# Bounded number of outstanding embedding gathers on the GpSimd queue of a raw-Bass DLRM tower kernel

A Trainium2 kernel in raw Bass, reviewed for correctness before it was run.

## The reference

~~~python
import numpy as np
import jax
import jax.numpy as jnp
def _softmax(x, axis=-1):
    return jax.nn.softmax(x, axis=axis)
def _gelu(x):
    return jax.nn.gelu(x, approximate=True)
def _silu(x):
    return jax.nn.silu(x)
def _sigmoid(x):
    return jax.nn.sigmoid(x)
def _layernorm(x, axis=-1, eps=1e-05):
    m = jnp.mean(x, axis=axis, keepdims=True)
    v = jnp.var(x, axis=axis, keepdims=True)
    return (x - m) / jnp.sqrt(v + eps)
def _scatter_add(tgt, idx, src, axis=0):
    return tgt.at[idx].add(src)
def _segment_sum(src, seg, n):
    return jax.ops.segment_sum(src, seg, n)
kernel_name = 'mk_dlrm_tower_d1_rec_r8_24e716'
def setup_inputs(seed: int=0):
    np.random.seed(seed)
    _w = jnp.asarray
    def _rec_inputs():
        import jax
        import jax.numpy as jnp
        _tk = jax.random.key(seed)
        ids = jnp.stack([jax.random.randint(jax.random.fold_in(_tk, 200 + f), (512,), 0, v, jnp.int32) for f, v in enumerate([12500, 1250, 1250, 1000, 12500, 125000, 1250, 12500, 1250, 1000, 1000, 1250, 12500, 12500, 1250, 1000, 1000, 1000, 1250, 12500, 1250, 1000, 12500, 12500, 1000, 1000])], axis=1)
        tbl_0 = 0.05 * jax.random.normal(jax.random.fold_in(_tk, 500 + 0), (12500, 128), jnp.float32)
        tbl_1 = 0.05 * jax.random.normal(jax.random.fold_in(_tk, 500 + 1), (1250, 128), jnp.float32)
        tbl_2 = 0.05 * jax.random.normal(jax.random.fold_in(_tk, 500 + 2), (1250, 128), jnp.float32)
        tbl_3 = 0.05 * jax.random.normal(jax.random.fold_in(_tk, 500 + 3), (1000, 128), jnp.float32)
        tbl_4 = 0.05 * jax.random.normal(jax.random.fold_in(_tk, 500 + 4), (12500, 128), jnp.float32)
        tbl_5 = 0.05 * jax.random.normal(jax.random.fold_in(_tk, 500 + 5), (125000, 128), jnp.float32)
        tbl_6 = 0.05 * jax.random.normal(jax.random.fold_in(_tk, 500 + 6), (1250, 128), jnp.float32)
        tbl_7 = 0.05 * jax.random.normal(jax.random.fold_in(_tk, 500 + 7), (12500, 128), jnp.float32)
        tbl_8 = 0.05 * jax.random.normal(jax.random.fold_in(_tk, 500 + 8), (1250, 128), jnp.float32)
        tbl_9 = 0.05 * jax.random.normal(jax.random.fold_in(_tk, 500 + 9), (1000, 128), jnp.float32)
        tbl_10 = 0.05 * jax.random.normal(jax.random.fold_in(_tk, 500 + 10), (1000, 128), jnp.float32)
        tbl_11 = 0.05 * jax.random.normal(jax.random.fold_in(_tk, 500 + 11), (1250, 128), jnp.float32)
        tbl_12 = 0.05 * jax.random.normal(jax.random.fold_in(_tk, 500 + 12), (12500, 128), jnp.float32)
        tbl_13 = 0.05 * jax.random.normal(jax.random.fold_in(_tk, 500 + 13), (12500, 128), jnp.float32)
        tbl_14 = 0.05 * jax.random.normal(jax.random.fold_in(_tk, 500 + 14), (1250, 128), jnp.float32)
        tbl_15 = 0.05 * jax.random.normal(jax.random.fold_in(_tk, 500 + 15), (1000, 128), jnp.float32)
        tbl_16 = 0.05 * jax.random.normal(jax.random.fold_in(_tk, 500 + 16), (1000, 128), jnp.float32)
        tbl_17 = 0.05 * jax.random.normal(jax.random.fold_in(_tk, 500 + 17), (1000, 128), jnp.float32)
        tbl_18 = 0.05 * jax.random.normal(jax.random.fold_in(_tk, 500 + 18), (1250, 128), jnp.float32)
        tbl_19 = 0.05 * jax.random.normal(jax.random.fold_in(_tk, 500 + 19), (12500, 128), jnp.float32)
        tbl_20 = 0.05 * jax.random.normal(jax.random.fold_in(_tk, 500 + 20), (1250, 128), jnp.float32)
        tbl_21 = 0.05 * jax.random.normal(jax.random.fold_in(_tk, 500 + 21), (1000, 128), jnp.float32)
        tbl_22 = 0.05 * jax.random.normal(jax.random.fold_in(_tk, 500 + 22), (12500, 128), jnp.float32)
        tbl_23 = 0.05 * jax.random.normal(jax.random.fold_in(_tk, 500 + 23), (12500, 128), jnp.float32)
        tbl_24 = 0.05 * jax.random.normal(jax.random.fold_in(_tk, 500 + 24), (1000, 128), jnp.float32)
        tbl_25 = 0.05 * jax.random.normal(jax.random.fold_in(_tk, 500 + 25), (1000, 128), jnp.float32)
        _rk = jax.random.fold_in(_tk, 7)
        r_dense_features = -0.000520686 + 1.00062 * jax.random.normal(jax.random.fold_in(_rk, 101), (512, 128), jnp.float32)
        W_top1 = 0.0405887 * jax.random.normal(jax.random.fold_in(_tk, 801), (607, 512), jnp.float32)
        W_top2 = 0.0441942 * jax.random.normal(jax.random.fold_in(_tk, 802), (512, 256), jnp.float32)
        W_top3 = 0.0625 * jax.random.normal(jax.random.fold_in(_tk, 803), (256, 1), jnp.float32)
        b_top1 = jnp.zeros((512,), jnp.float32)
        b_top2 = jnp.zeros((256,), jnp.float32)
        return (r_dense_features, ids, tbl_0, tbl_1, tbl_2, tbl_3, tbl_4, tbl_5, tbl_6, tbl_7, tbl_8, tbl_9, tbl_10, tbl_11, tbl_12, tbl_13, tbl_14, tbl_15, tbl_16, tbl_17, tbl_18, tbl_19, tbl_20, tbl_21, tbl_22, tbl_23, tbl_24, tbl_25, W_top1, b_top1, W_top2, b_top2, W_top3)
    r_dense_features, ids, tbl_0, tbl_1, tbl_2, tbl_3, tbl_4, tbl_5, tbl_6, tbl_7, tbl_8, tbl_9, tbl_10, tbl_11, tbl_12, tbl_13, tbl_14, tbl_15, tbl_16, tbl_17, tbl_18, tbl_19, tbl_20, tbl_21, tbl_22, tbl_23, tbl_24, tbl_25, W_top1, b_top1, W_top2, b_top2, W_top3 = _rec_inputs()
    def _L0_rec_setup():
        import jax, jax.numpy as jnp
        import numpy as np
        NUM_SPARSE = 26
        EMBED_DIM = 128
        BATCH = 2048
        key = jax.random.key(seed)
        k1, k2 = jax.random.split(key)
        dense_features = jax.random.normal(k1, (BATCH, EMBED_DIM), dtype=jnp.float32)
        sparse_features = jax.random.normal(k2, (BATCH, NUM_SPARSE, EMBED_DIM), dtype=jnp.float32)
        return {'dense_features': dense_features, 'sparse_features': sparse_features}
    _L0_rec_all = _L0_rec_setup()
    _L0_rec_in = {k: v for k, v in _L0_rec_all.items() if k in ()}
    del _L0_rec_all
    return {'r_dense_features': r_dense_features, 'ids': ids, 'tbl_0': tbl_0, 'tbl_1': tbl_1, 'tbl_2': tbl_2, 'tbl_3': tbl_3, 'tbl_4': tbl_4, 'tbl_5': tbl_5, 'tbl_6': tbl_6, 'tbl_7': tbl_7, 'tbl_8': tbl_8, 'tbl_9': tbl_9, 'tbl_10': tbl_10, 'tbl_11': tbl_11, 'tbl_12': tbl_12, 'tbl_13': tbl_13, 'tbl_14': tbl_14, 'tbl_15': tbl_15, 'tbl_16': tbl_16, 'tbl_17': tbl_17, 'tbl_18': tbl_18, 'tbl_19': tbl_19, 'tbl_20': tbl_20, 'tbl_21': tbl_21, 'tbl_22': tbl_22, 'tbl_23': tbl_23, 'tbl_24': tbl_24, 'tbl_25': tbl_25, 'W_top1': W_top1, 'b_top1': b_top1, 'W_top2': W_top2, 'b_top2': b_top2, 'W_top3': W_top3}
def reference(r_dense_features, ids, tbl_0, tbl_1, tbl_2, tbl_3, tbl_4, tbl_5, tbl_6, tbl_7, tbl_8, tbl_9, tbl_10, tbl_11, tbl_12, tbl_13, tbl_14, tbl_15, tbl_16, tbl_17, tbl_18, tbl_19, tbl_20, tbl_21, tbl_22, tbl_23, tbl_24, tbl_25, W_top1, b_top1, W_top2, b_top2, W_top3):
    import jax
    import jax.numpy as jnp
    def _L0_rec_ref(dense_features, sparse_features):
        import jax, jax.numpy as jnp
        import numpy as np
        NUM_SPARSE = 26
        EMBED_DIM = 128
        BATCH = 2048
        F = NUM_SPARSE + 1
        combined = jnp.concatenate([dense_features[:, None, :], sparse_features], axis=1)
        interactions = jnp.einsum('bfd,bgd->bfg', combined, combined)
        iu, ju = jnp.triu_indices(F, k=1)
        interactions_flat = interactions[:, iu, ju]
        return jnp.concatenate([dense_features, interactions_flat], axis=1)
    e = jnp.stack([tbl_0[ids[:, 0]], tbl_1[ids[:, 1]], tbl_2[ids[:, 2]], tbl_3[ids[:, 3]], tbl_4[ids[:, 4]], tbl_5[ids[:, 5]], tbl_6[ids[:, 6]], tbl_7[ids[:, 7]], tbl_8[ids[:, 8]], tbl_9[ids[:, 9]], tbl_10[ids[:, 10]], tbl_11[ids[:, 11]], tbl_12[ids[:, 12]], tbl_13[ids[:, 13]], tbl_14[ids[:, 14]], tbl_15[ids[:, 15]], tbl_16[ids[:, 16]], tbl_17[ids[:, 17]], tbl_18[ids[:, 18]], tbl_19[ids[:, 19]], tbl_20[ids[:, 20]], tbl_21[ids[:, 21]], tbl_22[ids[:, 22]], tbl_23[ids[:, 23]], tbl_24[ids[:, 24]], tbl_25[ids[:, 25]]], axis=1)
    z = _L0_rec_ref(r_dense_features, e)
    z = z.reshape(z.shape[0], -1)
    h = jnp.concatenate([z, r_dense_features], axis=1)
    h = jnp.maximum(h @ W_top1 + b_top1, 0.0)
    h = jnp.maximum(h @ W_top2 + b_top2, 0.0)
    y = h @ W_top3
    return y
_drawn_inputs = setup_inputs
def setup_inputs(seed=0):
    import zlib
    import numpy as np
    out = dict(_drawn_inputs(seed))
    spreads = {'b_top1': (0.0, 0.1), 'b_top2': (0.0, 0.1)}
    factors = {}
    for name, (base, spread) in spreads.items():
        noise = np.random.default_rng([zlib.crc32(name.encode()), seed]).standard_normal(out[name].shape)
        drawn = base * np.exp(spread * noise) if base else spread * noise
        out[name] = jnp.asarray(drawn.astype(out[name].dtype))
    for name, factor in factors.items():
        out[name] = (out[name] * factor).astype(out[name].dtype)
    return out
~~~

## The kernel before

This version passed the check below.

~~~python
from contextlib import ExitStack
import concourse.bass as bass
from concourse import mybir
F32 = mybir.dt.float32
F32R = mybir.dt.float32r
I32 = mybir.dt.int32
ALU = mybir.AluOpType
ACT = mybir.ActivationFunctionType
AX = mybir.AxisListType
P = 128
SLOTS = 32
ONEHOT = [10, 11, 16, 17, 18, 4]
DOTS_FROM = 20
GROUPS = [[[(0, 4)], [(19, 4)], [(23, 4)], [(4, 4)], [(12, 4)], [(8, 2)]],
          [[(0, 4)], [(19, 4)], [(23, 4)], [(5, 3)], [(12, 4)], [(8, 2)]]]
def features(group):
    return [f + k for f, n in group for k in range(n)]
ORDER = [
    "h h g0 h g1 h g2 h g3-5",
    "u0 h u1 g0 h g1 h g2 h g3 h g4-5",
    "u0-1 g0 h x0 l0:0 l1:0 g1 l2:0 l3:0 g2 e0 g3 d0-2:2 y0 x1 l0:1 l1:1 g4 d3-5:2 l2:1 g5 l3:1 e1",
    "u0-1 y1 p2 d0-5:3 g0 x2 l0:2 g1 l1:2 g2 l2:2 g3 l3:2 e2 g4 y2 g5",
    "u0-1 p3 x3 l0-3:3 e3 y3",
]
def half_of(m):
    n0 = len(ONEHOT) - 1
    return (0, m) if m < n0 else (1, m - n0)
def plan_steps():
    steps, hots = [], 0
    for t, line in enumerate(ORDER, -1):
        for word in line.split():
            kind, what = word[0], word[1:]
            what, _, tile = what.partition(":")
            first, _, last = what.partition("-")
            for n in range(int(first or 0), int(last or first or 0) + 1):
                if kind == "h":
                    steps.append(("hot", *half_of(hots)))
                    hots += 1
                else:
                    steps.append({"g": ("group", t + 1, n), "u": ("gram", t, n),
                                  "l": ("l1", int(tile or 0), n), "e": ("end", n), "y": ("y", n),
                                  "d": ("dot", int(tile or 0), n), "p": ("pairs", n), "x": ("x", n)}[kind])
    return steps
def dlrm_tower(nc, dense, ids, tables, w1, b1, w2, b2, w3, out):
    B, D = dense.shape
    NF = len(tables) + 1
    N1, N2 = w2.shape
    T = B // P
    HT = T // 2
    HB = HT * P
    NCOL = NF - 1
    NQ = (NCOL + 3) // 4
    GB = 4
    UG = 16
    GT = 2
    UB = GB * UG
    NU = P // UB
    GC = GT * NCOL
    BK = 512
    BG = UG // 2
    assert BG * GC <= BK
    NOHS = (len(ONEHOT) - 1, len(ONEHOT))
    R8 = 8
    RP = tables[ONEHOT[0] - 1].shape[0] // R8
    NG = len(GROUPS[0])
    NPAIR = NF * (NF - 1) // 2
    ACT_ONLY = 1
    ND = 2
    ACT_CHUNKS = (2, 4, 7)
    OHB = 16
    RAW = 2
    gathered = [f for g in GROUPS[0] for f in features(g) if f]
    assert D == P and N1 == BK and sorted(gathered + ONEHOT[:-1]) == list(range(1, NF))
    assert all(tables[f - 1].shape[0] == R8 * RP for f in ONEHOT) and w1.shape[0] == 2 * D + NPAIR
    assert {f for g in GROUPS[1] for f in features(g) if f} == set(gathered) - set(ONEHOT)
    steps = plan_steps()
    banked = [s for s in steps if s[0] in ("hot", "group", "pairs")]
    def bank_of(s):
        return banked.index(s) % 2
    def stored_by_act(s):
        return s[0] != "group" or s[1] >= 1 or s[2] not in (0, 2)
    def stored_count(s):
        return sum(stored_by_act(b) == stored_by_act(s) for b in banked[:banked.index(s) + 1])
    def pair_row(i):
        return D + i * NF - i * (i + 1) // 2
    NB = N1 // P
    SPREAD = tables[ONEHOT[0] - 1].shape[0] // R8 // 16 * 16
    KF = 4
    FOLDED_ONES = 3 * P // 4 + NF - 1 - 4 * KF
    def folds():
        for r in range(4):
            at = P // 4 * r
            k, top = KF, 4 * KF + 1
            if r == 0:
                yield k, k + 1, at + top, NF - top, KF - 1, at
                yield k + 1, k + 2, at + top + 4, NF - top - 4, KF - 2, at
            else:
                yield k, k + 2, at + top, NF - top, KF - 2, at
            if 4 * (KF + 2) + r < NCOL:
                yield k + 2, k + 3, at + top + 8, NF - top - 8, KF - 3, at
    def fold_to(i):
        for k0, k1, src, _, to, at in folds():
            if k0 <= i // 4 < k1 and src // 32 == i % 4:
                return to + i // 4 - k0, at + 32 * (i % 4) + i + 1 - src
    assert all(m <= 4 * (to + k - k0) + at // 32 + 1 for k0, k1, _, m, to, at in folds() for k in range(k0, k1))
    PACKS = len(list(folds())) + 1
    NDOT = NF - 1 - DOTS_FROM
    PARTS = []
    for first, n in ((0, NDOT // 2), (NDOT // 2, NDOT - NDOT // 2)):
        PARTS.append((first, n, sum(NDOT - i for i in range(first, first + n)), P // 4 * len(PARTS)))
    ONES_AT = PARTS[1][3] + PARTS[1][2]
    NPD = ONES_AT + 1
    assert DOTS_FROM == 4 * KF + 4 and PARTS[0][2] <= 4 * KF + 1 and NPD - PARTS[1][3] <= 4 * KF + 2
    dot_rows = gathered.index(DOTS_FROM)
    assert gathered[dot_rows:dot_rows + NDOT + 1] == list(range(DOTS_FROM, NF))
    def dot_at(i):
        first, _, _, at = PARTS[i >= PARTS[1][0]]
        return at + sum(NDOT - k for k in range(first, i))
    def dots_done(t, i, a):
        def parts(m):
            return -(-(NDOT - m) // (NDOT // 2))
        return (t - ND) * sum(map(parts, range(NDOT))) + sum(map(parts, range(i))) + a // (NDOT // 2)
    def act_stores(t, q):
        return q >= (0, 2, 2, 2)[t]
    def act_builds(h, c):
        return h == 0 and c in ACT_CHUNKS
    def chunks_built(h, n, c, on_act):
        return sum(act_builds(a, k) == on_act
                   for a in range(h + 1) for m in range(NOHS[0] if a < h else n + 1)
                   for k in range(R8 if (a, m) != (h, n) else c + 1))
    def next_hot(s):
        m = s[1] * NOHS[0] + s[2] + 1
        return half_of(m) if m < sum(NOHS) else None
    def groups_of(t):
        return GROUPS[t // HT]
    def chunk_no(h, n, c):
        return (h * NOHS[0] + n) * R8 + c
    with ExitStack() as ctx:
        def sb(name, shape, dt=F32):
            return ctx.enter_context(nc.sbuf_tensor(name, shape, dt))
        def sem(name):
            return ctx.enter_context(nc.semaphore(name))
        ids_i = sb("ids_i", [P, T, NF - 1], I32)
        ids_f = sb("ids_f", [P, T, NF - 1])
        ids_t = sb("ids_t", [NF - 1, B], F32R)
        x_rows = sb("x_rows", [P, T, D])
        rows = sb("rows", [P, 2, len(gathered), D])
        emb_t = sb("emb_t", [P, T, P, SLOTS])
        z = sb("z", [P, 2, NQ, P])
        w_pair = sb("w_pair", [P, KF + 1, N1])
        w_fold = sb("w_fold", [P, KF, N1])
        prod = sb("prod", [P, NDOT // 2, D])
        dots = sb("dots", [P, 2, NPD])
        w_x = sb("w_x", [P, N1])
        w_2 = sb("w_2", [P, N1 // P, N2])
        w_3 = sb("w_3", [P, N2 // P])
        b_2 = sb("b_2", [P, N2 // P])
        zeros = sb("zeros", [P, 1])
        ident = sb("ident", [P, P])
        ident_r = sb("ident_r", [NF - 1, NF - 1], F32R)
        row_i = sb("row_i", [P, R8], I32)
        row_no = sb("row_no", [P, R8])
        neg_row = sb("neg_row", [P, R8])
        tab = sb("tab", [P, RAW, R8, D])
        tab_hi = sb("tab_hi", [P, NOHS[1], R8, D], F32R)
        tab_lo = sb("tab_lo", [P, NOHS[1], R8, D], F32R)
        hot = sb("hot", [P, OHB, HB], F32R)
        away = sb("away", [P, 2, HB])
        h1_t = sb("h1_t", [P, 2, NB, P])
        w_xb = h1_t[:, 1].rearrange("p c b -> p (c b)")
        h2_t = sb("h2_t", [P, N2 // P, P])
        y = sb("y", [1, P, T])
        ps = ctx.enter_context(nc.psum_tensor("ps", [P, 8, BK], F32))
        ROT, GRAM, H = 0, 2, 6
        IDV, IDA = (2, 6), 4
        ids_in = sem("ids_in")
        x_in = sem("x_in")
        tab_in = [sem(f"tab_in{n}") for n in range(NOHS[1])]
        w_pair_in = sem("w_pair_in")
        w_fold_in = sem("w_fold_in")
        folded = [sem(f"folded{t}") for t in range(ND)]
        w_x_in = sem("w_x_in")
        w_2_in = sem("w_2_in")
        small_in = sem("small_in")
        rows_in = [[sem(f"rows_in{t}_{g}") for g in range(NG)] for t in range(T)]
        y_out = sem("y_out")
        zeros_ready = sem("zeros_ready")
        w_pair_zeroed = sem("w_pair_zeroed")
        ident_zeroed = sem("ident_zeroed")
        ident_ready = sem("ident_ready")
        row_i_ready = sem("row_i_ready")
        row_no_ready = sem("row_no_ready")
        pads_ready = sem("pads_ready")
        ids_f_ready = sem("ids_f_ready")
        ids_t_ps = sem("ids_t_ps")
        ids_t_ready = sem("ids_t_ready")
        w_x_ready = sem("w_x_ready")
        ids_bc_dve = sem("ids_bc_dve")
        ids_bc_act = sem("ids_bc_act")
        hi_ready = sem("hi_ready")
        lo_ready = sem("lo_ready")
        hot_dve = sem("hot_dve")
        away_ready = sem("away_ready")
        hot_act = sem("hot_act")
        hot_used = sem("hot_used")
        group_ps = sem("group_ps")
        stored_dve = sem("stored_dve")
        stored_act = sem("stored_act")
        gram_ps = sem("gram_ps")
        z_dve = sem("z_dve")
        z_act = sem("z_act")
        prod_ready = sem("prod_ready")
        dots_ready = sem("dots_ready")
        dots_ps = sem("dots_ps")
        l1_ps = sem("l1_ps")
        h1_ready = sem("h1_ready")
        l2_ps = sem("l2_ps")
        h2_act = sem("h2_act")
        h2_dve = sem("h2_dve")
        y_ps = sem("y_ps")
        y_ready = sem("y_ready")
        def wait_stored(eng, s):
            eng.wait_ge(stored_act if stored_by_act(s) else stored_dve, stored_count(s))
        def wait_z(eng, units):
            eng.wait_ge(z_act, units)
            if units > ACT_ONLY * NU:
                eng.wait_ge(z_dve, units - ACT_ONLY * NU)
        def wait_z_free(eng, t):
            eng.wait_ge(l1_ps, (t - 1) * NB)
        def z_copies(t, u):
            bank = GRAM + 2 * (u % 2)
            for q in range(GB):
                for r in range(4):
                    cols = NCOL if t < ND else DOTS_FROM
                    nq = len(range(r, cols, 4))
                    own = q % GT * NCOL
                    src = ps[32 * q:32 * q + SLOTS, bank:bank + 2, 0:BG * GC].rearrange(
                        "p k (g c) -> p k g c", g=BG)[:, :, :, own + r:own + cols:4]
                    dst = z[32 * r:32 * r + SLOTS, t % 2, 0:nq, u * UB:(u + 1) * UB].rearrange(
                        "p n (k g b) -> p k g b n", k=2, b=GB)[:, :, :, q, :]
                    yield q, src, dst
        def h2_ps(m):
            return ps[:, H + m, BK - N2:BK - N2 + P]
        Y_PS = ps[:, H, BK - P:BK]
        def block_ps(c):
            return ps[:, H + c % 2, c // 2 * P:(c // 2 + 1) * P]
        def group_copies(s):
            _, t, g = s
            m = 0
            for f0, n in groups_of(t)[g]:
                yield (emb_t[:, t, :, f0:f0 + n],
                       ps[:, ROT + bank_of(s), m * P:(m + n) * P].rearrange("p (f b) -> p b f", f=n))
                m += n
        block = ctx.enter_context(nc.Block())
        @block.sync
        def _(sp):
            sp.dma_start(ids_i[:], ids.rearrange("(p t) f -> p t f", p=P)).then_inc(ids_in, 16)
            def load_table(n):
                if n >= RAW:
                    sp.wait_ge(lo_ready, n - RAW + 1)
                f = ONEHOT[n]
                lines = tables[f - 1].rearrange("(p c) d -> p c d", c=R8)
                for p0, p1 in ((0, SPREAD), (SPREAD, RP)):
                    sp.dma_start(tab[p0:p1, n % RAW], lines[p0:p1]).then_inc(tab_in[n], 16)
            for n in range(NOHS[0]):
                load_table(n)
            sp.dma_start(w_x[:], w1[0:D, :]).then_inc(w_x_in, 16)
            sp.dma_start(w_xb, w1[D + NPAIR:, :]).then_inc(w_x_in, 16)
            sp.dma_start(w_2[:], w2.rearrange("(c p) n -> p c n", p=P)).then_inc(w_2_in, 16)
            with nc.allow_non_contiguous_dma(reason="two short columns"):
                sp.dma_start(b_2[:], b2.rearrange("(m p) -> p m", p=P)).then_inc(small_in, 16)
                sp.dma_start(w_3[:], w3.rearrange("(m p) a -> p (m a)", p=P)).then_inc(small_in, 16)
            sp.wait_ge(w_pair_zeroed, 1)
            for i in range(DOTS_FROM):
                at = 32 * (i % 4)
                sp.dma_start(w_pair[at + i + 1:at + NF, i // 4, :],
                             w1[pair_row(i):pair_row(i) + NF - 1 - i, :]).then_inc(w_pair_in, 16)
            for first, _, n, at in PARTS:
                w0 = pair_row(DOTS_FROM + first)
                sp.dma_start(w_pair[at:at + n, KF, :], w1[w0:w0 + n, :]).then_inc(w_pair_in, 16)
            sp.dma_start(w_pair[ONES_AT:NPD, KF, :], b1.rearrange("(a n) -> a n", a=1)).then_inc(w_pair_in, 16)
            load_table(NOHS[0])
            sp.wait_ge(w_pair_in, 16 * (DOTS_FROM + 3))
            sp.dma_start(w_fold[:], w_pair[:, 0:KF, :]).then_inc(w_fold_in, 16)
            sp.wait_ge(w_fold_in, 16)
            for i in range(4 * KF, NCOL):
                k, at = fold_to(i)
                sp.dma_start(w_fold[at:at + NF - 1 - i, k, :],
                             w1[pair_row(i):pair_row(i) + NF - 1 - i, :]).then_inc(w_fold_in, 16)
            sp.dma_start(w_fold[FOLDED_ONES:FOLDED_ONES + 1, KF - 1, :], b1.rearrange("(a n) -> a n", a=1)).then_inc(w_fold_in, 16)
            for t in range(ND):
                wait_z(sp, (t + 1) * NU)
                for k0, k1, src, m, to, at in folds():
                    sp.dma_start(z[at:at + m, t % 2, to:to + k1 - k0, :],
                                 z[src:src + m, t % 2, k0:k1, :]).then_inc(folded[t], 16)
                at = 32 * (NCOL % 4)
                sp.dma_start(z[FOLDED_ONES:FOLDED_ONES + 1, t % 2, KF - 1, :],
                             z[at:at + 1, t % 2, NQ - 1, :]).then_inc(folded[t], 16)
            sp.wait_ge(y_ready, T)
            sp.dma_start(out.rearrange("b a -> a b"), y[:].rearrange("a p t -> a (p t)")).then_inc(y_out, 16)
            sp.wait_ge(y_out, 16)
        @block.gpsimd
        def _(pool):
            nc.gpsimd.memset(ident[:], 0.0).then_inc(ident_zeroed, 1)
            nc.gpsimd.iota(row_i[:], pattern=[[1, R8]], base=0, channel_multiplier=R8).then_inc(row_i_ready, 1)
            pool.wait_ge(ident_zeroed, 1)
            nc.gpsimd.affine_select(out=ident[:], in_=ident[:], compare_op=ALU.not_equal, fill=1.0, base=0,
                                    pattern=[[-1, P]], channel_multiplier=1).then_inc(ident_ready, 1)
            pool.wait_ge(ids_in, 16)
            for t in range(T):
                if t >= 2:
                    pool.wait_ge(group_ps, (t - 1) * NG)
                for g, group in enumerate(groups_of(t)):
                    for f in features(group):
                        if f:
                            pool.indirect_dma_start(
                                out=rows[:, t % 2, gathered.index(f), :], out_offset=None, in_=tables[f - 1],
                                in_offset=bass.IndirectOffsetOnAxis(ids_i[:, t, f - 1:f], 0),
                            ).then_inc(rows_in[t][g], 16)
        @block.scalar
        def _(act):
            act.dma_start(x_rows[:], dense.rearrange("(p t) d -> p t d", p=P)).then_inc(x_in, 16)
            act.wait_ge(zeros_ready, 1)
            nc.scalar.copy(w_pair[:].rearrange("p k n -> p (k n)"),
                           zeros[:].to_broadcast([P, (KF + 1) * N1])).then_inc(w_pair_zeroed, 1)
            def split_hi(n):
                act.wait_ge(tab_in[n], 32)
                nc.scalar.copy(tab_hi[0:RP, n], tab[0:RP, n % RAW]).then_inc(hi_ready, 1)
            def build_hots(h, n):
                act.wait_ge(ids_bc_act, n + 1)
                def one_hot(c):
                    a = chunks_built(h, n, c, True)
                    act.wait_ge(away_ready, a)
                    k = chunk_no(h, n, c)
                    if k >= OHB:
                        act.wait_ge(hot_used, k - OHB + 1)
                    nc.scalar.activation(hot[0:RP, k % OHB], away[0:RP, a % 2], ACT.Relu, bias=1.0,
                                         scale=-1.0).then_inc(hot_act, 1)
                for m, c in enumerate(ACT_CHUNKS):
                    a = chunks_built(h, n, c, True)
                    if a == 1:
                        act.wait_ge(row_no_ready, 1)
                    if a > 2:
                        act.wait_ge(hot_act, a - 2)
                    nc.scalar.activation(away[0:RP, a % 2], ps[0:RP, IDA + n % 2, 0:HB], ACT.Abs,
                                         bias=neg_row[0:RP, c:c + 1]).then_inc(away_ready, 1)
                    if m:
                        one_hot(ACT_CHUNKS[m - 1])
                one_hot(ACT_CHUNKS[-1])
            def store_hot(s):
                _, h, n = s
                act.wait_ge(hot_used, chunk_no(h, n, R8 - 1) + 1)
                nc.scalar.copy(emb_t[:, h * HT:(h + 1) * HT, :, ONEHOT[n]],
                               ps[:, ROT + bank_of(s), 0:HB].rearrange("p (t b) -> p t b", t=HT)).then_inc(stored_act, 1)
            split_hi(0)
            build_hots(0, 0)
            split_hi(1)
            for s in steps:
                if s[0] == "hot":
                    ahead = next_hot(s)
                    if ahead and ahead[0] == 0:
                        build_hots(*ahead)
                        if ahead[1] + 1 < NOHS[0]:
                            split_hi(ahead[1] + 1)
                    if s == ("hot", 1, 2):
                        split_hi(NOHS[0])
                    store_hot(s)
                if s[0] == "group" and stored_by_act(s):
                    act.wait_ge(group_ps, s[1] * NG + s[2] + 1)
                    copies = list(group_copies(s))
                    for dst, src in copies[:-1]:
                        nc.scalar.copy(dst, src)
                    nc.scalar.copy(*copies[-1]).then_inc(stored_act, 1)
                elif s[0] == "gram":
                    _, t, u = s
                    act.wait_ge(gram_ps, t * NU + u + 1)
                    if u == 0 and t >= 2:
                        wait_z_free(act, t)
                    last = None
                    for q, src, dst in z_copies(t, u):
                        if act_stores(t, q):
                            last = nc.scalar.copy(dst, src)
                    last.then_inc(z_act, 1)
                elif s[0] == "pairs":
                    t = s[1]
                    act.wait_ge(dots_ps, t - ND + 1)
                    wait_z(act, (t + 1) * NU)
                    for _, _, n, at in PARTS:
                        n += at + n == ONES_AT
                        last = nc.scalar.copy(z[at:at + n, t % 2, KF, :], ps[at:at + n, ROT + bank_of(s), 0:P])
                    last.then_inc(stored_act, 1)
                elif s[0] == "l1":
                    _, t, c = s
                    if c == 0 and t >= 2:
                        act.wait_ge(l2_ps, 2 * (t - 1))
                    act.wait_ge(l1_ps, t * NB + c + 1)
                    nc.scalar.activation(h1_t[:, t % 2, c], block_ps(c), ACT.Relu).then_inc(h1_ready, 1)
                elif s[0] == "end":
                    t = s[1]
                    if t == 0:
                        act.wait_ge(small_in, 32)
                    act.wait_ge(l2_ps, 2 * t + 1)
                    if t >= 1:
                        act.wait_ge(y_ps, t)
                    nc.scalar.activation(h2_t[:, 0], h2_ps(0), ACT.Relu, bias=b_2[:, 0:1]).then_inc(h2_act, 1)
                elif s[0] == "y":
                    t = s[1]
                    act.wait_ge(y_ps, t + 1)
                    nc.scalar.copy(y[:, :, t], Y_PS[0:1]).then_inc(y_ready, 1)
        @block.vector
        def _(dve):
            nc.vector.memset(zeros[:], 0.0).then_inc(zeros_ready, 1)
            nc.vector.memset(emb_t[:, 0:HT, :, NF:], 0.0)
            dve.wait_ge(ids_in, 16)
            nc.vector.tensor_copy(ids_f[:], ids_i[:]).then_inc(ids_f_ready, 1)
            dve.wait_ge(ident_ready, 1)
            nc.vector.tensor_copy(ident_r[:], ident[0:NF - 1, 0:NF - 1])
            dve.wait_ge(row_i_ready, 1)
            nc.vector.tensor_scalar(neg_row[:], row_i[:], -1.0, None, ALU.mult)
            nc.vector.tensor_copy(row_no[:], row_i[:]).then_inc(row_no_ready, 1)
            dve.wait_ge(ids_t_ps, 1)
            nc.vector.tensor_copy(ids_t[:], ps[0:NF - 1, IDV[1], :]).then_inc(ids_t_ready, 1)
            dve.wait_ge(row_no_ready, 1)
            def split_lo(n):
                dve.wait_ge(hi_ready, n + 1)
                nc.vector.tensor_tensor(tab_lo[0:RP, n], tab[0:RP, n % RAW], tab_hi[0:RP, n].bitcast(F32),
                                        ALU.subtract).then_inc(lo_ready, 1)
            def build_hots(h, n):
                dve.wait_ge(ids_bc_dve, h * NOHS[0] + n + 1)
                for c in range(R8):
                    if h == 0 and c == 3:
                        split_lo(n)
                    if not act_builds(h, c):
                        k = chunk_no(h, n, c)
                        if k >= OHB:
                            dve.wait_ge(hot_used, k - OHB + 1)
                        nc.vector.tensor_scalar(hot[0:RP, k % OHB], ps[0:RP, IDV[h] + n % 2, 0:HB], row_no[0:RP, c:c + 1],
                                                None, ALU.is_equal).then_inc(hot_dve, 1)
            build_hots(0, 0)
            nc.vector.memset(emb_t[:, HT:, :, NF:], 0.0)
            nc.vector.memset(dots[:, :, PARTS[0][2]:PARTS[1][3]], 0.0)
            nc.vector.memset(dots[:, :, ONES_AT:], 1.0)
            at = 32 * (NCOL % 4)
            nc.vector.memset(z[at:at + 1, :, NQ - 1, :], 1.0).then_inc(pads_ready, 1)
            for s in steps:
                if s[0] == "hot":
                    if s == ("hot", 1, 3):
                        split_lo(NOHS[0])
                    if next_hot(s):
                        build_hots(*next_hot(s))
                elif s[0] == "group" and not stored_by_act(s):
                    dve.wait_ge(group_ps, s[1] * NG + s[2] + 1)
                    copies = list(group_copies(s))
                    for dst, src in copies[:-1]:
                        nc.vector.tensor_copy(dst, src)
                    nc.vector.tensor_copy(*copies[-1]).then_inc(stored_dve, 1)
                elif s[0] == "gram":
                    _, t, u = s
                    if (t, u) == (0, 0):
                        dve.wait_ge(w_x_in, 32)
                        nc.vector.tensor_tensor(w_x[:], w_x[:], w_xb, ALU.add).then_inc(w_x_ready, 1)
                    if t < ACT_ONLY:
                        continue
                    dve.wait_ge(gram_ps, t * NU + u + 1)
                    if u == 0 and t >= 2:
                        wait_z_free(dve, t)
                    mine = [(dst, src) for q, src, dst in z_copies(t, u) if not act_stores(t, q)]
                    for dst, src in mine[:-1]:
                        nc.vector.tensor_copy(dst, src)
                    nc.vector.tensor_copy(*mine[-1]).then_inc(z_dve, 1)
                elif s[0] == "dot":
                    _, t, i = s
                    if i == 0:
                        for g, group in enumerate(groups_of(t)):
                            if max(features(group)) >= DOTS_FROM:
                                dve.wait_ge(rows_in[t][g], 16 * len(features(group)))
                    left = rows[:, t % 2, dot_rows + i:dot_rows + i + 1, :]
                    for a in range(0, NDOT - i, NDOT // 2):
                        n = min(NDOT // 2, NDOT - i - a)
                        if dots_done(t, i, a):
                            dve.wait_ge(dots_ready, dots_done(t, i, a))
                        right = dot_rows + i + 1 + a
                        nc.vector.tensor_tensor(prod[:, 0:n], left.to_broadcast([P, n, D]), rows[:, t % 2, right:right + n, :],
                                                ALU.mult).then_inc(prod_ready, 1)
                        dve.wait_ge(prod_ready, dots_done(t, i, a) + 1)
                        at = dot_at(i) + a
                        nc.vector.tensor_reduce(out=dots[:, t % 2, at:at + n], in_=prod[:, 0:n],
                                                axis=AX.X, op=ALU.add).then_inc(dots_ready, 1)
                elif s[0] == "end":
                    t = s[1]
                    if t == 0:
                        dve.wait_ge(small_in, 32)
                    dve.wait_ge(l2_ps, 2 * t + 2)
                    if t >= 1:
                        dve.wait_ge(y_ps, t)
                    nc.vector.tensor_scalar(h2_t[:, 1], h2_ps(1), b_2[:, 1:2], 0.0, ALU.add, ALU.max).then_inc(h2_dve, 1)
        @block.tensor
        def _(pe):
            pe.wait_ge(ids_f_ready, 1)
            pe.wait_ge(ident_ready, 1)
            for t in range(T):
                last = nc.tensor.transpose(ps[0:NF - 1, IDV[1], t * P:(t + 1) * P], ids_f[:, t], ident[:])
            last.then_inc(ids_t_ps, 1)
            def broadcast_ids(h, n):
                f = ONEHOT[n] - 1
                picks = ident_r[:, f:f + 1].to_broadcast([NF - 1, P])
                if n >= 2:
                    pe.wait_ge(hot_dve, chunks_built(h, n - 2, R8 - 1, False))
                    if h == 0:
                        pe.wait_ge(hot_act, chunks_built(0, n - 2, R8 - 1, True))
                cols = ids_t[:, h * HB:(h + 1) * HB]
                nc.tensor.matmul(ps[:, IDV[h] + n % 2, 0:HB], picks, cols, start=True, stop=True).then_inc(ids_bc_dve, 1)
                if h == 0:
                    nc.tensor.matmul(ps[:, IDA + n % 2, 0:HB], picks, cols, start=True, stop=True).then_inc(ids_bc_act, 1)
            def wait_bank(s):
                k = banked.index(s)
                if k >= 2:
                    wait_stored(pe, banked[k - 2])
            def x_part(t, c):
                if t * NB + c >= 2:
                    pe.wait_ge(h1_ready, t * NB + c - 1)
                nc.tensor.matmul(block_ps(c), w_x[:, c * P:(c + 1) * P], emb_t[:, t, :, 0], start=True, stop=False)
            pe.wait_ge(ids_t_ready, 1)
            broadcast_ids(0, 0)
            broadcast_ids(0, 1)
            for s in steps:
                if s[0] == "hot":
                    _, h, n = s
                    wait_bank(s)
                    if h == 0 or n == NOHS[0]:
                        pe.wait_ge(hi_ready, n + 1)
                    bank = ps[:, ROT + bank_of(s), 0:HB]
                    for c in range(R8):
                        on_act = act_builds(h, c)
                        pe.wait_ge(hot_act if on_act else hot_dve, chunks_built(h, n, c, on_act))
                        one_hot = hot[0:RP, chunk_no(h, n, c) % OHB]
                        nc.tensor.matmul(bank, tab_hi[0:RP, n, c], one_hot, start=c == 0, stop=False)
                        if (h == 0 or n == NOHS[0]) and c == 0:
                            pe.wait_ge(lo_ready, n + 1)
                        nc.tensor.matmul(bank, tab_lo[0:RP, n, c], one_hot,
                                         start=False, stop=c == R8 - 1).then_inc(hot_used, 1)
                    m = h * NOHS[0] + n + 2
                    if m < sum(NOHS):
                        broadcast_ids(*half_of(m))
                elif s[0] == "group":
                    _, t, g = s
                    feats = features(groups_of(t)[g])
                    if 0 in feats:
                        pe.wait_ge(x_in, 16)
                    pe.wait_ge(rows_in[t][g], 16 * (len(feats) - (0 in feats)))
                    wait_bank(s)
                    for m, f in enumerate(feats):
                        src = rows[:, t % 2, gathered.index(f), :] if f else x_rows[:, t]
                        last = nc.tensor.transpose(ps[:, ROT + bank_of(s), m * P:(m + 1) * P], src, ident[:])
                    last.then_inc(group_ps, 1)
                elif s[0] == "gram":
                    _, t, u = s
                    if u == 0:
                        if t == 0:
                            pe.wait_ge(pads_ready, 1)
                        for b in [("group", t, g) for g in range(NG)] + [("hot", t // HT, NOHS[t // HT] - 1)]:
                            wait_stored(pe, b)
                        if t == 0:
                            pe.wait_ge(hot_dve, chunks_built(0, NOHS[0] - 1, R8 - 1, False))
                            pe.wait_ge(hot_act, chunks_built(0, NOHS[0] - 1, R8 - 1, True))
                    k = t * NU + u
                    if k >= 2:
                        wait_z(pe, k - 1)
                    for g in range(UG):
                        bank, col = GRAM + 2 * (u % 2) + g // BG, g % BG * GC
                        for q in range(0, GB, GT):
                            b0 = u * UB + g * GB + q
                            last = nc.tensor.matmul(ps[32 * q:32 * (q + GT), bank, col:col + GC],
                                                    emb_t[:, t, b0:b0 + GT, :].rearrange("p b f -> p (b f)"),
                                                    emb_t[:, t, b0:b0 + GT, 0:NCOL], start=True, stop=True)
                    last.then_inc(gram_ps, 1)
                elif s[0] == "pairs":
                    t = s[1]
                    pe.wait_ge(dots_ready, dots_done(t + 1, 0, 0))
                    wait_bank(s)
                    nc.tensor.transpose(ps[0:NPD, ROT + bank_of(s), 0:P], dots[:, t % 2], ident[:]).then_inc(dots_ps, 1)
                elif s[0] == "x":
                    t = s[1]
                    if t == 0:
                        pe.wait_ge(hot_dve, chunks_built(1, NOHS[1] - 1, R8 - 1, False))
                        pe.wait_ge(w_x_ready, 1)
                        pe.wait_ge(w_fold_in, 16 * (NCOL - 4 * KF + 2))
                    if t == ND:
                        pe.wait_ge(w_pair_in, 16 * (DOTS_FROM + 3))
                    if t >= 1:
                        pe.wait_ge(y_ready, t)
                    x_part(t, 1)
                    x_part(t, 0)
                elif s[0] == "l1":
                    _, t, c = s
                    cols = slice(c * P, (c + 1) * P)
                    if c >= 2:
                        x_part(t, c)
                    elif c == 0 and t < ND:
                        pe.wait_ge(folded[t], 16 * PACKS)
                    elif c == 0:
                        wait_z(pe, (t + 1) * NU)
                    weights, nk = (w_fold, KF) if t < ND else (w_pair, KF + 1)
                    for k in range(nk):
                        if (c, k) == (0, KF):
                            wait_stored(pe, ("pairs", t))
                        last = nc.tensor.matmul(block_ps(c), weights[:, k, cols], z[:, t % 2, k, :],
                                                start=False, stop=k == nk - 1)
                    last.then_inc(l1_ps, 1)
                elif s[0] == "end":
                    t = s[1]
                    if t == 0:
                        pe.wait_ge(w_2_in, 16)
                    for m in range(N2 // P):
                        for c in range(NB):
                            if m == 0:
                                pe.wait_ge(h1_ready, t * NB + max(c + 1, NB - 1))
                            last = nc.tensor.matmul(h2_ps(m), w_2[:, c, m * P:(m + 1) * P], h1_t[:, t % 2, c],
                                                    start=c == 0, stop=c == NB - 1)
                        last.then_inc(l2_ps, 1)
                elif s[0] == "y":
                    t = s[1]
                    if t == 0:
                        pe.wait_ge(small_in, 32)
                    pe.wait_ge(h2_act, t + 1)
                    nc.tensor.matmul(Y_PS, w_3[:, 0:1].to_broadcast([P, P]), h2_t[:, 0], start=True, stop=False)
                    pe.wait_ge(h2_dve, t + 1)
                    nc.tensor.matmul(Y_PS, w_3[:, 1:2].to_broadcast([P, P]), h2_t[:, 1], start=False, stop=True).then_inc(y_ps, 1)
def kernel(**inputs):
    import numpy as _np
    import concourse.bacc as _bacc
    from concourse import mybir as _mybir
    from concourse.bass_utils import run_bass_kernel_spmd as _run
    nc = _bacc.Bacc("TRN2", target_bir_lowering=False, num_devices=1)
    arrays, aps = {}, {}
    tables = [f"tbl_{n}" for n in range(26)]
    for name in ["r_dense_features", "ids", *tables, "W_top1", "b_top1", "W_top2", "b_top2", "W_top3"]:
        a = _np.ascontiguousarray(inputs[name])
        arrays[f"in_{name}_dram"] = a
        aps[name] = nc.dram_tensor(f"in_{name}_dram", a.shape, _mybir.dt.from_np(a.dtype), kind="ExternalInput").ap()
    out = nc.dram_tensor("out_dram", (inputs["r_dense_features"].shape[0], 1), F32, kind="ExternalOutput").ap()
    dlrm_tower(nc, aps["r_dense_features"], aps["ids"], [aps[n] for n in tables], aps["W_top1"], aps["b_top1"],
               aps["W_top2"], aps["b_top2"], aps["W_top3"], out)
    r = _run(nc, [arrays], core_ids=[0])
    return r.results[0]["out_dram"]
~~~

## The change

The kernel gathers embedding rows for four batch tiles with indirect DMAs issued from GpSimd, which until now were issued as fast as the queue would take them. The change keeps at most `FLIGHT = 2` gathers outstanding. A list `landed` records tile, group and ordinal of each gather, and before a new issue GpSimd waits on the group semaphore of the gather two places back. The data that consumers read, and the counts they wait for, stay as they were.

~~~diff
--- before.py
+++ after.py
@@ -68,8 +68,9 @@
     ND = 2
     ACT_CHUNKS = (2, 4, 7)
     OHB = 16
     RAW = 2
+    FLIGHT = 2
     gathered = [f for g in GROUPS[0] for f in features(g) if f]
     assert D == P and N1 == BK and sorted(gathered + ONEHOT[:-1]) == list(range(1, NF))
     assert all(tables[f - 1].shape[0] == R8 * RP for f in ONEHOT) and w1.shape[0] == 2 * D + NPAIR
     assert {f for g in GROUPS[1] for f in features(g) if f} == set(gathered) - set(ONEHOT)
@@ -306,18 +307,23 @@
             pool.wait_ge(ident_zeroed, 1)
             nc.gpsimd.affine_select(out=ident[:], in_=ident[:], compare_op=ALU.not_equal, fill=1.0, base=0,
                                     pattern=[[-1, P]], channel_multiplier=1).then_inc(ident_ready, 1)
             pool.wait_ge(ids_in, 16)
+            landed = []
             for t in range(T):
                 if t >= 2:
                     pool.wait_ge(group_ps, (t - 1) * NG)
                 for g, group in enumerate(groups_of(t)):
-                    for f in features(group):
-                        if f:
-                            pool.indirect_dma_start(
-                                out=rows[:, t % 2, gathered.index(f), :], out_offset=None, in_=tables[f - 1],
-                                in_offset=bass.IndirectOffsetOnAxis(ids_i[:, t, f - 1:f], 0),
-                            ).then_inc(rows_in[t][g], 16)
+                    fetched = [f for f in features(group) if f]
+                    for n, f in enumerate(fetched):
+                        if len(landed) >= FLIGHT:
+                            t0, g0, n0 = landed[-FLIGHT]
+                            pool.wait_ge(rows_in[t0][g0], 16 * n0)
+                        pool.indirect_dma_start(
+                            out=rows[:, t % 2, gathered.index(f), :], out_offset=None, in_=tables[f - 1],
+                            in_offset=bass.IndirectOffsetOnAxis(ids_i[:, t, f - 1:f], 0),
+                        ).then_inc(rows_in[t][g], 16)
+                        landed.append((t, g, n + 1))
         @block.scalar
         def _(act):
             act.dma_start(x_rows[:], dense.rearrange("(p t) d -> p t d", p=P)).then_inc(x_in, 16)
             act.wait_ge(zeros_ready, 1)
~~~

## The check

The check is the build for the chip, then a run in the instruction-level simulator with its race detector on. The run must end, and the outputs must be finite and agree with the reference within bounds. The ways it can end:

A. it passes
B. a data race: two accesses to the same memory (SBUF, PSUM or DRAM) that nothing orders, a PSUM bank conflict among them
C. a semaphore race: a wait that different increments can meet, or an increment or clear that is not ordered with a wait and can change what the wait sees
D. deadlock or hang: instructions wait on each other for ever, whether the build finds the cycle, the simulator stops, or the run times out
E. NaN or inf turns up in an output or on the way
F. wrong values: finite, but they differ from the reference by more than the check allows
G. a read of memory that was never written or still holds another tile's data, or an access out of bounds
H. the build refuses the kernel: no space, an operand or instruction that the hardware rules do not allow, or a check of the builder such as low-precision accumulation
I. the chip stops the program with an error

## The review, before the run

Only the Pool stream changes, so the questions are what its new waits mean, whether they can block for ever, and whether they disturb the consumers of `rows`.

**Consumers of `rows`: safe.** PE waits `pe.wait_ge(rows_in[t][g], 16 * (len(feats) - (0 in feats)))`, which is the full count of the group. DVE waits `16 * len(features(group))` on groups with features of 20 and above, none of which holds feature 0, so those are also full counts. Each gather still increments its group's semaphore by 16, once.

**Reuse of `rows`: safe.** Slot `t % 2` is rewritten at t = 2 and 3 behind `pool.wait_ge(group_ps, (t - 1) * NG)`. The DVE dots read only tiles 2 and 3, and their slots are not overwritten afterwards.

**Deadlock: none found.** Each new wait names a gather already issued earlier in the same Pool stream. Such a gather needs nothing further from Pool to finish. `group_ps` for tiles 0 and 1 depends on gathers already issued. The values are reachable: `n0` never exceeds the number of gathers issued on that semaphore.

**Indices: safe.** `fetched` drops feature 0 as before. `landed[-FLIGHT]` is read only once two entries exist. `gathered.index(f)` and the offsets column `ids_i[:, t, f - 1:f]` are unchanged. No shape, dtype or arithmetic changes, so neither values nor build legality are affected.

**The new waits on `rows_in`: the doubtful place.** The semaphore belongs to a group, not to a gather, and two gathers may be outstanding.

- At t = 0, g = 0, `fetched` is [1, 2, 3]. Gathers of features 1 and 2 are issued with no wait, and both increment `rows_in[0][0]`.
- Before feature 3, `landed[-2]` is (0, 0, 1), so Pool runs `pool.wait_ge(rows_in[0][0], 16)`.
- At that moment up to 32 increments are outstanding on this semaphore. Sixteen can come from the first gather, from the second, or eight from each.

The Trainium skill, "DMA: Bandwidth & Descriptors", says the engines of a DMA post their increments independently, that completion is not FIFO per issuing engine, and that a count of 16·k on a shared semaphore can pass before DMA k has landed. Issue from one queue therefore does not repair this.

The pattern repeats. A wait is ambiguous whenever the last two issued gathers share a group. With 3, 4, 4, 4, 4, 2 gathers in tiles 0 and 1, and 3, 4, 4, 3, 4, 2 in tiles 2 and 3, there are 82 gathers, 80 waits, and 57 ambiguous ones. Only waits that cross a group boundary with the earlier group complete, such as `rows_in[0][0] >= 48`, are well defined.

The physical harm is small, since the wait only throttles and no data is read on its strength. A race detector that checks semaphores does not need harmed data, though. It needs a wait that different increments can meet, and this is one.

The rest of the kernel avoids the pattern. `tab_in` is one semaphore per table, `folded` one per tile, and `w_pair_in`, `w_x_in` and `small_in` are waited for at their full counts. The wait `sp.wait_ge(w_fold_in, 16)` comes while only one DMA has been issued on that semaphore. The earlier pass is thus no evidence that partial counts are tolerated.

Least trust: `pool.wait_ge(rows_in[t0][g0], 16 * n0)`, first met before the third gather. The main way to pass is a detector that treats gathers from one Pool queue as completing in order. A semaphore per flight slot, or one outstanding gather per semaphore, would remove the doubt.

Chances: A 22%, B 2%, C 71%, D 2%, E 0.5%, F 0.5%, G 0.5%, H 1%, I 0.5%.

Forecast: C

## The result

The version failed with a semaphore race.

~~~text
SemaphoreRace: Pool (I-151) waits for semaphore $115 rows_in0_0 >= 16, which can be met by Pool (I-145) (incremented it to 16) and also by Pool (I-148) (incremented it to 32): on hardware the wait may pass after either.
~~~

## The repair

A later version passed the same check. Against the failing version:

~~~diff
--- before.py
+++ after.py
@@ -69,7 +69,6 @@
     ACT_CHUNKS = (2, 4, 7)
     OHB = 16
     RAW = 2
-    FLIGHT = 2
     gathered = [f for g in GROUPS[0] for f in features(g) if f]
     assert D == P and N1 == BK and sorted(gathered + ONEHOT[:-1]) == list(range(1, NF))
     assert all(tables[f - 1].shape[0] == R8 * RP for f in ONEHOT) and w1.shape[0] == 2 * D + NPAIR
@@ -308,21 +307,20 @@
             nc.gpsimd.affine_select(out=ident[:], in_=ident[:], compare_op=ALU.not_equal, fill=1.0, base=0,
                                     pattern=[[-1, P]], channel_multiplier=1).then_inc(ident_ready, 1)
             pool.wait_ge(ids_in, 16)
-            landed = []
             for t in range(T):
                 if t >= 2:
                     pool.wait_ge(group_ps, (t - 1) * NG)
                 for g, group in enumerate(groups_of(t)):
                     fetched = [f for f in features(group) if f]
                     for n, f in enumerate(fetched):
-                        if len(landed) >= FLIGHT:
-                            t0, g0, n0 = landed[-FLIGHT]
-                            pool.wait_ge(rows_in[t0][g0], 16 * n0)
+                        if n == 1 and g:
+                            pool.wait_ge(rows_in[t][g - 1], 16 * sum(a > 0 for a in features(groups_of(t)[g - 1])))
+                        elif n == 1 and t:
+                            pool.wait_ge(rows_in[t - 1][NG - 1], 16 * len(features(groups_of(t - 1)[NG - 1])))
                         pool.indirect_dma_start(
                             out=rows[:, t % 2, gathered.index(f), :], out_offset=None, in_=tables[f - 1],
                             in_offset=bass.IndirectOffsetOnAxis(ids_i[:, t, f - 1:f], 0),
                         ).then_inc(rows_in[t][g], 16)
-                        landed.append((t, g, n + 1))
         @block.scalar
         def _(act):
             act.dma_start(x_rows[:], dense.rearrange("(p t) d -> p t d", p=P)).then_inc(x_in, 16)
~~~

## Which parts matter

Each of these was run through the same check:

- only the part of the repair at lines 318 to 320 (from `if len(landed) >= FLIGHT:`) of the failing version: passed the check
- only the part of the repair at lines 325 to 325 (from `landed.append((t, g, n + 1))`) of the failing version: passed the check

## Why

The fault is the pair of lines `t0, g0, n0 = landed[-FLIGHT]` and `pool.wait_ge(rows_in[t0][g0], 16 * n0)`. They wait for a partial count on a semaphore that belongs to a whole group, while a later gather on the same semaphore is already outstanding.

At t = 0, g = 0 the first group has features 0 to 3, so `fetched` is [1, 2, 3].

- The gather of feature 1 is issued with `landed` empty. Its increment can bring `rows_in[0][0]` to 16.
- The gather of feature 2 is issued with one entry in `landed`. Its increment can bring the same semaphore to 32.
- Before the gather of feature 3, `landed[-2]` is (0, 0, 1), so Pool waits for `rows_in[0][0]` to reach 16.

Both gathers are unordered against each other at that point, so either can supply the 16. The message reports this. Pool's wait on `rows_in0_0 >= 16` occurs only once in the code: the later Pool waits on that semaphore ask for 32 and 48. I-151 therefore carries this first new wait, and I-145 and I-148 are the increments of the first and second gathers.

The pattern recurs for every group except the last group of tile 3, on whose semaphore Pool never waits. A wait with `n0` below the group's gather count is issued while the group's next gather is also outstanding. With groups of 3, 4, 4, 4, 4, 2 in tiles 0 and 1 and 3, 4, 4, 3, 4, 2 in tiles 2 and 3, this counts to 57 of 80 waits. The tool names only one, and no run shows what it would say of the rest.

The repair at lines 318 to 320 replaces the wait. Before the second gather of a group, Pool waits for the previous group's full total. For a first group in a later tile, it waits for the last group of the previous tile. Every gather on that semaphore has been issued by then, and the full total needs all of them, so nothing short of all the increments can meet the wait. This cures the ambiguity rather than hiding it, and it passed alone.

Deleting line 325, `landed.append((t, g, n + 1))`, also passed alone, by another route. With `landed` always empty, `len(landed) >= FLIGHT` is never true and no new wait is issued. Pool then behaves as in the version before the change. This removes the race together with the limit. It also confirms that the waits, and nothing else in the diff, caused the failure.

Deleting `FLIGHT = 2` and `landed = []` is tidying. Neither line issues an instruction, and neither deletion could stand alone, since the names would still be used.

The repaired pacing is not the original one. In the first tile the first group runs unthrottled. Later, a group of four plus the first gather of the next can be outstanding, so up to five instead of two. The evidence does not settle whether a bound of exactly two can be kept. A separate semaphore per flight slot might be one way, but consumers now wait on the group semaphores and would have to change with it (not run).

## On a chip

The early wake-up is possible on a chip: the Trainium skill, "DMA: Bandwidth & Descriptors", says that two DMAs in flight on one semaphore can fill each other's count. By the code, wrong results should not follow, because the wait only paces Pool, PE and DVE wait for full group counts, and reuse of `rows` is guarded by `group_ps`. The limit of two would merely not hold strictly; no chip run is shown.

## The review in hindsight

The forecast was right, and the review named the exact wait that the tool reported. The deciding step was to list what is outstanding at the first wait: "At that moment up to 32 increments are outstanding on this semaphore." It also kept apart two questions that are easily merged, whether data is harmed and whether the wait has a single meaning.

Its remaining doubt was a detector that treats gathers from one Pool queue as completing in order. The message rules that out for this check, since I-145 and I-148 are both Pool instructions and either is accepted as meeting the wait.

One suggestion was incomplete. It offered "A semaphore per flight slot" as a remedy without noting that PE and DVE wait on `rows_in[t][g]`, so moving the gathers' increments would mean rewriting those waits. The repair avoided this by waiting for whole groups on the existing semaphores.

## What to carry to other kernels

When a change adds a wait on a semaphore that several DMAs increment, list every DMA that may have been issued on it when the wait runs. If the count asked for is less than the total that all of these add, and no earlier wait has already settled that count, different increments can meet the wait, even when all come from one queue. Wait for the full total of everything issued, or give each DMA in flight its own semaphore. A wait that only throttles and guards no data is held to the same rule by this check.
